# Causal masking of the attention scores moved from PE mask products to VectorE pre-fills of PSUM, with a new layout for the second score tile and matching semaphores

A Trainium2 kernel in raw Bass, reviewed for correctness before it was run.

## The reference

~~~python
import numpy as np
import jax
import jax.numpy as jnp
def _softmax(x, axis=-1):
    return jax.nn.softmax(x, axis=axis)
def _gelu(x):
    return jax.nn.gelu(x, approximate=True)
def _silu(x):
    return jax.nn.silu(x)
def _sigmoid(x):
    return jax.nn.sigmoid(x)
def _layernorm(x, axis=-1, eps=1e-05):
    m = jnp.mean(x, axis=axis, keepdims=True)
    v = jnp.var(x, axis=axis, keepdims=True)
    return (x - m) / jnp.sqrt(v + eps)
def _scatter_add(tgt, idx, src, axis=0):
    return tgt.at[idx].add(src)
def _segment_sum(src, seg, n):
    return jax.ops.segment_sum(src, seg, n)
kernel_name = 'mk_seq_preln_d1_jaxref_r8_38cda3'
def setup_inputs(seed: int=0):
    np.random.seed(seed)
    _w = jnp.asarray
    def _L0_attn_setup():
        import jax, jax.numpy as jnp
        import numpy as np
        HEADS, D_MODEL, D_V = (16, 128, 64)
        D_K = D_MODEL // HEADS
        key = jax.random.key(seed)
        k1, k2, k3, k4, k5 = jax.random.split(key, 5)
        B, T = (2, 256)
        s = 1.0 / np.sqrt(D_MODEL)
        return {'x': jax.random.normal(k1, (B, T, D_MODEL), dtype=jnp.float32), 'Wq': jax.random.normal(k2, (D_MODEL, HEADS * D_K), dtype=jnp.float32) * s, 'Wk': jax.random.normal(k3, (D_MODEL, HEADS * D_K), dtype=jnp.float32) * s, 'Wv': jax.random.normal(k4, (D_MODEL, HEADS * D_V), dtype=jnp.float32) * s, 'Wo': jax.random.normal(k5, (HEADS * D_V, D_MODEL), dtype=jnp.float32) * (1.0 / np.sqrt(HEADS * D_V))}
    _L0_attn_in = _L0_attn_setup()
    def _L0_ffn_setup():
        import jax, jax.numpy as jnp
        import numpy as np
        NUM_EXPERTS = 8
        EXPERT_CAPACITY = 2.0
        key = jax.random.key(seed)
        k1, k2, k3, k4 = jax.random.split(key, 4)
        B, T, C, H, E = (4, 512, 128, 512, NUM_EXPERTS)
        x = jax.random.normal(k1, (B, T, C), jnp.float32)
        gate_w = jax.random.normal(k2, (C, E), jnp.float32) * 0.02
        w1 = jax.random.normal(k3, (E, C, H), jnp.float32) * 0.02
        w2 = jax.random.normal(k4, (E, H, C), jnp.float32) * 0.02
        return {'x': x, 'gate_w': gate_w, 'w1': w1, 'w2': w2}
    _L0_ffn_in = _L0_ffn_setup()
    _d = {'L0_attn_x': _L0_attn_in['x'], 'L0_attn_Wq': _L0_attn_in['Wq'], 'L0_attn_Wk': _L0_attn_in['Wk'], 'L0_attn_Wv': _L0_attn_in['Wv'], 'L0_attn_Wo': _L0_attn_in['Wo'], 'L0_ffn_gate_w': _L0_ffn_in['gate_w'], 'L0_ffn_w1': _L0_ffn_in['w1'], 'L0_ffn_w2': _L0_ffn_in['w2']}
    _x0 = _d['L0_attn_x']
    _d['L0_attn_x'] = jax.random.normal(jax.random.fold_in(jax.random.key(seed), 1), (16, 256, 128), dtype=_x0.dtype)
    del _x0
    return _d
def reference(L0_attn_x, L0_attn_Wq, L0_attn_Wk, L0_attn_Wv, L0_attn_Wo, L0_ffn_gate_w, L0_ffn_w1, L0_ffn_w2):
    def _L0_attn_ref(x, Wq, Wk, Wv, Wo):
        import jax, jax.numpy as jnp
        import numpy as np
        HEADS, D_MODEL, D_V = (16, 128, 64)
        D_K = D_MODEL // HEADS
        B, T, _ = x.shape
        scale = jnp.asarray(np.sqrt(D_K), x.dtype)
        q = (x @ Wq).reshape(B, T, HEADS, D_K).transpose(0, 2, 1, 3)
        k = (x @ Wk).reshape(B, T, HEADS, D_K).transpose(0, 2, 1, 3)
        v = (x @ Wv).reshape(B, T, HEADS, D_V).transpose(0, 2, 1, 3)
        scores = jnp.einsum('bhqd,bhkd->bhqk', q, k) / scale
        causal = jnp.triu(jnp.ones((T, T), dtype=bool), k=1)
        scores = jnp.where(causal, jnp.asarray(-jnp.inf, scores.dtype), scores)
        attn = jax.nn.softmax(scores, axis=-1)
        ctx = jnp.einsum('bhqk,bhkd->bhqd', attn, v)
        out = ctx.transpose(0, 2, 1, 3).reshape(B, T, HEADS * D_V)
        return out @ Wo
    def _L0_ffn_ref(x, gate_w, w1, w2):
        import jax, jax.numpy as jnp
        import numpy as np
        NUM_EXPERTS = 8
        EXPERT_CAPACITY = 2.0
        B, T, C = x.shape
        E = gate_w.shape[1]
        cap = int(EXPERT_CAPACITY * T / E)
        scores = jnp.einsum('BTC,CE->BTE', x, gate_w)
        probs = jax.nn.softmax(scores, axis=-1)
        probs_et = jnp.transpose(probs, (0, 2, 1))
        top_p, top_idx = jax.lax.top_k(probs_et, cap)
        xin = jnp.take_along_axis(x[:, None, :, :], top_idx[..., None], axis=2)
        h = jax.nn.gelu(jnp.einsum('BElC,ECH->BElH', xin, w1), approximate=False)
        y = jnp.einsum('BElH,EHC->BElC', h, w2)
        y = y * top_p[..., None]
        b_idx = jnp.arange(B)[:, None, None]
        out = jnp.zeros((B, T, C), x.dtype).at[b_idx, top_idx].add(y)
        return out
    x = L0_attn_x
    x = x + _L0_attn_ref(_layernorm(x, axis=-1), L0_attn_Wq, L0_attn_Wk, L0_attn_Wv, L0_attn_Wo)
    x = x + _L0_ffn_ref(_layernorm(x, axis=-1), L0_ffn_gate_w, L0_ffn_w1, L0_ffn_w2)
    return x
_drawn_inputs = setup_inputs
def setup_inputs(seed=0):
    import zlib
    import numpy as np
    out = dict(_drawn_inputs(seed))
    spreads = {}
    factors = {'L0_ffn_gate_w': 5.358, 'L0_ffn_w1': 4.79, 'L0_ffn_w2': 4.711}
    for name, (base, spread) in spreads.items():
        noise = np.random.default_rng([zlib.crc32(name.encode()), seed]).standard_normal(out[name].shape)
        drawn = base * np.exp(spread * noise) if base else spread * noise
        out[name] = jnp.asarray(drawn.astype(out[name].dtype))
    for name, factor in factors.items():
        out[name] = (out[name] * factor).astype(out[name].dtype)
    return out
~~~

## The kernel before

This version passed the check below.

Parts that the change does not touch are left out, as marked.

~~~python
import numpy as np
import concourse.bass as bass
from concourse import mybir
from contextlib import ExitStack
F32 = mybir.dt.float32
F32R = mybir.dt.float32r
BF16 = mybir.dt.bfloat16
U32 = mybir.dt.uint32
ALU = mybir.AluOpType
ACT = mybir.ActivationFunctionType
AX = mybir.AxisListType
P = 128
B, T, D = 16, 256, 128
TB = T // P
H, DK, DV = 16, 8, 64
HG = 4
G = H // HG
ROWS = P // HG
HALF = P // 2
UNITS = B * G
E, FF = 8, 512
CAP = 2 * T // E
HC = FF // P
EPS = 1e-5
MASKED = -1e30
RING = 2
def has(index, n):
    return not isinstance(index, int) or 0 <= index < n
def await_count(engine, sem, count):
    if not isinstance(count, int) or count > 0:
        engine.wait_ge(sem, count)
def bcast(ap, axis, n):
    ap = ap.unsqueeze(axis)
    shape = list(ap.shape)
# ... lines 35 to 38 left out
def block_kernel(nc, x, w_q, w_k, w_v, w_o, gate_w, w1, w2, out):
    x_tiles = x.rearrange("b (t p) d -> p (b t) d", p=P)
    out_tiles = out.rearrange("b (t p) d -> p (b t) d", p=P)
    with ExitStack() as ctx:
        def sb(name, shape, dt=F32, scope=ctx):
            return scope.enter_context(nc.sbuf_tensor(name, shape, dt))
        def sem(name, scope=ctx):
            return scope.enter_context(nc.semaphore(name))
# ... lines 47 to 52 left out
        with nc.sbuf_tensor("k_diag_even", [P, G, HG, T], F32R) as k_diag_even:
# ... lines 54 to 60 left out
def attention(nc, x_tiles, w_q, w_k, w_v, w_o, gate_w, w1, w2,
              x_all, xg_hi, xg_lo, gate_logit, ident, w1_raw, w2_sb, k_diag_even, experts_loaded):
    with ExitStack() as ctx:
        def sb(name, shape, dt=F32):
            return ctx.enter_context(nc.sbuf_tensor(name, shape, dt))
        def ps(name, shape):
            return ctx.enter_context(nc.psum_tensor(name, shape, F32))
        def sem(name):
            return ctx.enter_context(nc.semaphore(name))
# ... lines 70 to 73 left out
        wv_hi = sb("wv_hi", [P, H * DV], F32R)
        wv_lo = sb("wv_lo", [P, H * DV], F32R)
        wo_sb = sb("wo_sb", [P, H * DV // P, D])
        gate_sb = sb("gate_sb", [P, E])
        ident_bf = sb("ident_bf", [P, P], BF16)
        causal = sb("causal", [P, P], BF16)
        half_rows = sb("half_rows", [P, 2, P], BF16)
        half_masks = sb("half_masks", [P, 2, HALF], BF16)
        causal_halves = sb("causal_halves", [P, 2, HALF], BF16)
        low_rows_of = sb("low_rows_of", [P, 2, P], BF16)
        neg_half = sb("neg_half", [P, TB])
        eps_sb = sb("eps_sb", [P, TB])
        holds_wait = sb("holds_wait", [P, 1])
        bn6 = sb("bn6", [P, TB, 6])
        mv1 = sb("mv1", [P, TB, 2])
        var1 = sb("var1", [P, TB])
# ... lines 90 to 102 left out
        qk_lo = sb("qk_lo", [P, 2, T], F32R)
        qT = [sb(f"qT{r}", [P, G, T], F32R) for r in range(RING)]
        k_diag = [k_diag_even, sb("k_diag_odd", [P, G, HG, T], F32R)]
        q_rows = nc.dram_tensor("q_rows", [H, 4, DK, T], F32).ap()
        k_rows = nc.dram_tensor("k_rows", [H, 4, DK, T], F32).ap()
        neg_max = sb("neg_max", [P, RING, 2, HG])
        sums = sb("sums", [P, RING, 2, HG])
        inv = sb("inv", [P, RING, 2, HG])
        prob = [sb(f"prob{r}", [P, HG * 3 * P]) for r in range(RING)]
        probn = [sb(f"probn{r}", [P, HG * 3 * P]) for r in range(RING)]
        probT = [sb(f"probT{r}", [P, HG * 3 * P]) for r in range(RING)]
        s0_ps = ps("s0_ps", [P, HG, P])
        s1_ps = ps("s1_ps", [P, HG, T])
        t_ps = [ps(f"t_ps{r}", [P, 512]) for r in range(RING)]
        ctx_ps = ps("ctx_ps", [P, 2, T])
        misc_ps = [ps(f"misc_ps{r}", [P, 512]) for r in range(RING)]
        XPARTS = (0, 1, 4, 8, 12, 16)
        x_loaded = [sem(f"x_loaded{i}") for i in range(len(XPARTS) - 1)]
        wqk_loaded = sem("wqk_loaded")
        wv_loaded = sem("wv_loaded")
        wo_loaded = sem("wo_loaded")
        consts = sem("consts")
        consts2 = sem("consts2")
        zeroed = sem("zeroed")
        halves = sem("halves")
        w_hi = sem("w_hi")
        w_lo = sem("w_lo")
        bn1_done = sem("bn1_done")
        stats1 = sem("stats1")
        var1_done = sem("var1_done")
        rstd1_done = sem("rstd1_done")
# ... lines 134 to 143 left out
        v_ready = sem("v_ready")
        s0_done = sem("s0_done")
        s1_done = sem("s1_done")
        max0 = sem("max0")
        max1 = sem("max1")
        exp0 = sem("exp0")
        exp1 = sem("exp1")
        inv0 = sem("inv0")
        inv1 = sem("inv1")
        normed = sem("normed")
        t_done = sem("t_done")
        t_act = sem("t_act")
        t_dve = sem("t_dve")
        ctx_done = sem("ctx_done")
# ... lines 158 to 171 left out
        QK_STORES = 16 * 8
        QK_LOADS = 16 * (1 + HG)
        Q_HI, Q_LO = (0, q_rows, (0, 1)), (0, q_rows, (2, 3))
        K_HI, K_LO = (1, k_rows, (0, 2)), (1, k_rows, (1, 3))
        def store_rows(engine, source, rows):
            w, to, copies = rows
            for copy in copies:
                engine.dma_start(to[:, copy, :, :], f32(source[:, w, :])).then_inc(qk_stored, 16)
        def batches(engine, batch):
            for b in range(-2, 4):
# ... lines 182 to 189 left out
        def _(sp):
# ... lines 191 to 200 left out
            for b in range(B):
# ... lines 202 to 214 left out
                sp.dma_start(f32(qT[b % RING][:, :, :]),
                             q_rows.rearrange("(j i) r d t -> (i r d) j t", j=G)).then_inc(qk_loaded, 16)
                for i in range(HG):
                    sp.dma_start(f32(k_diag[b % RING][i * ROWS:(i + 1) * ROWS, :, i, :]),
                                 k_rows.rearrange("(j i) r d t -> i (r d) j t", j=G)[i]).then_inc(qk_loaded, 16)
                if b == 0:
# ... lines 221 to 227 left out
        def _(pool):
            nc.gpsimd.memset(ident[:, :], 0.0).then_inc(consts, 1)
            nc.gpsimd.memset(ident_bf[:, :], 0.0).then_inc(consts, 1)
            nc.gpsimd.memset(causal[:, :], 0.0).then_inc(consts, 1)
            nc.gpsimd.memset(neg_half[:, :], -0.5)
            nc.gpsimd.memset(eps_sb[:, :], EPS).then_inc(consts, 1)
            pool.wait_ge(consts, 4)
            for m in (ident, ident_bf):
                nc.gpsimd.affine_select(out=m[:, :], in_=m[:, :], compare_op=ALU.not_equal, fill=1.0, base=0,
                                        pattern=[[-1, P]], channel_multiplier=1).then_inc(consts2, 1)
            nc.gpsimd.affine_select(out=causal[:, :], in_=causal[:, :], compare_op=ALU.is_ge, fill=MASKED,
                                    base=0, pattern=[[-1, P]], channel_multiplier=1).then_inc(consts2, 1)
            def zeros_and_masks():
                nc.gpsimd.memset(f32(k_diag[0][:, :, :, :]), 0.0).then_inc(zeroed, 1)
                nc.gpsimd.memset(causal_halves[:, :, :], 0.0).then_inc(consts, 1)
                nc.gpsimd.memset(low_rows_of[:, :, :], 0.0).then_inc(consts, 1)
                pool.wait_ge(consts, 6)
                pool.wait_ge(consts2, 3)
                nc.gpsimd.affine_select(out=causal_halves[:, :, :], in_=causal_halves[:, :, :], compare_op=ALU.is_ge,
                                        fill=MASKED, base=0, pattern=[[-HALF, 2], [-1, HALF]],
                                        channel_multiplier=1).then_inc(halves, 1)
                for a, base in ((0, -HALF), (1, HALF)):
                    nc.gpsimd.affine_select(out=low_rows_of[:, a, :], in_=low_rows_of[:, a, :], compare_op=ALU.not_equal,
                                            fill=1.0, base=base, pattern=[[-1, P]], channel_multiplier=1).then_inc(halves, 1)
                pool.wait_ge(halves, 3)
                lower, upper = slice(0, HALF), slice(HALF, P)
                for rows, a in ((lower, 0), (upper, 1)):
                    nc.gpsimd.tensor_copy(half_masks[rows, 0, :], causal_halves[rows, a, :])
                    nc.gpsimd.tensor_copy(half_masks[rows, 1, :], causal_halves[rows, a, :])
                nc.gpsimd.tensor_copy(half_rows[lower, 0, :], ident_bf[lower, :])
                nc.gpsimd.tensor_copy(half_rows[upper, 0, :], low_rows_of[upper, 0, :])
                nc.gpsimd.tensor_copy(half_rows[lower, 1, :], low_rows_of[lower, 1, :])
                nc.gpsimd.tensor_copy(half_rows[upper, 1, :], ident_bf[upper, :]).then_inc(halves, 1)
                pool.wait_ge(halves, 4)
                for at in (HALF - 1, P - 1):
                    nc.gpsimd.affine_select(out=half_masks[:, 1, :], in_=half_masks[:, 1, :], compare_op=ALU.not_equal,
                                            fill=MASKED, base=-at, pattern=[[0, HALF]], channel_multiplier=1).then_inc(halves, 1)
                    nc.gpsimd.affine_select(out=half_rows[:, 1, lower], in_=half_rows[:, 1, lower], compare_op=ALU.not_equal,
                                            fill=1.0, base=-at, pattern=[[0, HALF]], channel_multiplier=1).then_inc(halves, 1)
                    nc.gpsimd.affine_select(out=half_rows[:, 1, upper], in_=half_rows[:, 1, upper], compare_op=ALU.not_equal,
                                            fill=0.0, base=-at, pattern=[[0, HALF]], channel_multiplier=1).then_inc(halves, 1)
                    pool.wait_ge(halves, 7 if at < HALF else 10)
                nc.gpsimd.memset(f32(k_diag[1][:, :, :, :]), 0.0).then_inc(zeroed, 1)
            def batch(b, par):
                for j in range(G):
                    u, r = b * G + j, j % RING
                    if has(u, UNITS):
                        pool.wait_ge(inv0, u + 1)
                        await_count(pool, t_done, (u - 1) * 3)
                        nc.gpsimd.tensor_tensor(
                            probn[r][:, 0:HG * P].rearrange("p (i k) -> p i k", i=HG),
                            prob[r][:, 0:HG * P].rearrange("p (i k) -> p i k", i=HG),
                            bcast(inv[:, r, 0, :], 2, P), ALU.mult).then_inc(normed, 1)
                    if j == 1 and has(b + 2, B):
                        pool.wait_ge(stats1, b + 3)
                        nc.gpsimd.tensor_tensor(var1[:, :], mv1[:, :, 1], eps_sb[:, :], ALU.add).then_inc(var1_done, 1)
                        pool.wait_ge(var1_done, b + 3)
                        nc.gpsimd.tensor_tensor(rstd1[:, :], var1[:, :], neg_half[:, :], ALU.pow).then_inc(rstd1_done, 1)
                        if isinstance(b, int) and b == -2:
                            zeros_and_masks()
                    if j == 0 and has(b - 2, B):
                        pool.wait_ge(stats2, b - 1)
                        nc.gpsimd.tensor_tensor(var2[:, :], mv2[:, :, 1], eps_sb[:, :], ALU.add).then_inc(var2_done, 1)
                        pool.wait_ge(var2_done, b - 1)
                        nc.gpsimd.tensor_tensor(rstd2[:, :], var2[:, :], neg_half[:, :], ALU.pow).then_inc(rstd2_done, 1)
                    if has(u, UNITS):
                        pool.wait_ge(inv1, u + 1)
                        nc.gpsimd.tensor_tensor(
                            probn[r][:, HG * P:].rearrange("p (i k) -> p i k", i=HG),
                            prob[r][:, HG * P:].rearrange("p (i k) -> p i k", i=HG),
                            bcast(inv[:, r, 1, :], 2, T), ALU.mult).then_inc(normed, 1)
            batches(pool, batch)
        @block.scalar
        def _(act):
            act.wait_ge(wqk_loaded, 32)
            for w in range(2):
                nc.scalar.activation(wqk_hi[:, w, :], wqk_raw[:, w, :], ACT.Copy,
                                     scale=(DK ** -0.5 if w == 0 else 1.0)).then_inc(w_hi, 1)
            def exps(r, block_, scores, keys, first, done):
                for i in range(HG):
                    last = nc.scalar.activation(
                        prob[r][:, first + i * keys:first + (i + 1) * keys], scores[:, i, :], ACT.Exp,
                        bias=neg_max[:, r, block_, i:i + 1], accum_out=sums[:, r, block_, i:i + 1])
                last.then_inc(done, 1)
            def batch(b, par):
                for j in range(G):
                    u = b * G + j
                    r1, r2, rm = (j + 1) % RING, j % RING, (j + 1) % RING
                    if j == 3 and has(b + 2, B):
                        act.wait_ge(xT_done, b + 3)
                        nc.scalar.activation(xT_hi[par][:, :], misc_ps[0][:, 0:T], ACT.Copy).then_inc(xT_hi_done, 1)
                    if has(u + 1, UNITS):
                        act.wait_ge(max0, u + 2)
                        await_count(act, normed, u * 2)
                        exps(r1, 0, s0_ps, P, 0, exp0)
                    if has(u - 1, UNITS):
                        act.wait_ge(t_done, (u - 1) * 3 + 1)
                        await_count(act, ctx_done, u - 2)
                        nc.scalar.activation(probT[rm][:, 0:512], t_ps[rm][:, :], ACT.Copy).then_inc(t_act, 1)
                    if has(u + 1, UNITS):
                        act.wait_ge(max1, u + 2)
                        exps(r1, 1, s1_ps, T, HG * P, exp1)
                    if j == 3 and has(b + 2, B):
                        act.wait_ge(qk_done, b + 3)
                        await_count(act, qk_stored, QK_STORES * (b + 2))
                        nc.scalar.activation(qk_hi[:, :, :], misc_ps[1][:, :].rearrange("p (a t) -> p a t", a=2),
                                             ACT.Copy).then_inc(qk_hi_done, 1)
                        if isinstance(b, int) and b == -2:
                            act.wait_ge(qk_hi_done, 1)
                            store_rows(act, qk_hi, K_HI)
# ... lines 338 to 340 left out
                            store_rows(act, qk_lo, K_LO)
                    if has(u + 2, UNITS):
                        w, q = u + 2, (j + 2) % G
                        vb = par if j < 2 else 1 - par
                        act.wait_ge(v_done, w + 1)
                        await_count(act, ctx_done, w - q - G)
                        nc.scalar.activation(v_sb[vb][:, q % 2, (q // 2) * 512:(q // 2 + 1) * 512],
                                             misc_ps[0][:, :], ACT.Copy).then_inc(v_ready, 1)
                    if has(u - 1, UNITS):
                        act.wait_ge(t_done, (u - 1) * 3 + 2)
                        nc.scalar.activation(probT[rm][:, 512:1024], t_ps[1 - rm][:, :], ACT.Copy).then_inc(t_act, 1)
# ... lines 352 to 357 left out
        def _(dve):
# ... lines 359 to 379 left out
            def batch(b, par):
                for j in range(G):
                    u = b * G + j
                    r1, r2, rm = (j + 1) % RING, j % RING, (j + 1) % RING
                    if has(u + 1, UNITS):
                        dve.wait_ge(s1_done, u + 2)
                        nc.vector.tensor_reduce(out=neg_max[:, r1, 1, :], in_=s1_ps[:, :, :], axis=AX.X,
                                                op=ALU.max, negate=True).then_inc(max1, 1)
                    if j == 0 and has(b - 3, B):
                        dve.wait_ge(gate_done, b - 2)
                        nc.vector.tensor_copy(gate_logit[:, bass.ds((b - 3) * TB, TB), :],
                                              misc_ps[0][:, 0:TB * E].rearrange("p (t e) -> p t e", t=TB)).then_inc(gate_ready, 1)
                    if j == 2 and has(b - 2, B):
# ... lines 393 to 399 left out
                    if j == 3 and has(b - 1, B):
                        tiles = bass.ds((b - 1) * TB, TB)
                        dve.wait_ge(wo_done, b)
                        nc.vector.tensor_tensor(x_all[:, tiles, :], misc_ps[1][:, 0:T].rearrange("p (t d) -> p t d", t=TB),
                                                x_all[:, tiles, :], ALU.add).then_inc(x1_ready, 1)
                    if has(u + 1, UNITS):
                        dve.wait_ge(exp0, u + 2)
                        nc.vector.reciprocal(inv[:, r1, 0, :], sums[:, r1, 0, :]).then_inc(inv0, 1)
                    if j == 0 and has(b + 2, B):
                        if isinstance(b, int) and b < 0:
                            dve.wait_ge(x_loaded[b + 2], 16)
                        if isinstance(b, int) and b == 2:
                            for i in range(2, len(XPARTS) - 1):
                                dve.wait_ge(x_loaded[i], 16)
                        norm_stats(lambda tb: x_all[:, (b + 2) * TB + tb, :], bn6, mv1, bn1_done, b + 3, stats1)
                    if j == 1 and has(b - 2, B):
                        dve.wait_ge(rstd2_done, b - 1)
                        await_count(dve, x2T_done, b - 2)
                        await_count(dve, xg_lo_done, b - 2)
                        norm(xn2, lambda tb: x_all[:, (b - 2) * TB + tb, :], mv2, rstd2, xn2_ready)
                    if j == 1 and isinstance(b, int) and b == -2:
                        split_qk_weights()
                    if j == 2 and has(b + 2, B):
                        dve.wait_ge(rstd1_done, b + 3)
                        await_count(dve, xT_done, b + 2)
                        norm(xn1, lambda tb: x_all[:, (b + 2) * TB + tb, :], mv1, rstd1, xn1_ready)
                    if j == 3 and has(b - 2, B):
                        dve.wait_ge(xg_hi_done, b - 1)
                        tiles = bass.ds((b - 2) * TB, TB)
                        nc.vector.tensor_tensor(xg_lo[:, tiles, :], xn2[:, :, :], f32(xg_hi[:, tiles, :]),
                                                ALU.subtract).then_inc(xg_lo_done, 1)
                    if j == 3 and has(b - 1, B):
                        dve.wait_ge(x1_ready, b)
                        await_count(dve, rstd2_done, b - 1)
                        norm_stats(lambda tb: x_all[:, (b - 1) * TB + tb, :], bn6b, mv2, bn2_done, b, stats2)
                    if has(u - 2, UNITS):
                        cb = par if j >= 2 else 1 - par
                        g = (j - 2) % G
                        dve.wait_ge(ctx_done, u - 1)
                        await_count(dve, wo_done, b - 1 if j >= 2 else b - 2)
                        nc.vector.tensor_copy(ctxT[cb][:, 2 * g:2 * g + 2, :], ctx_ps[:, :, :]).then_inc(ctx_ready, 1)
                    if has(u - 1, UNITS):
                        dve.wait_ge(t_done, (u - 1) * 3 + 3)
                        await_count(dve, ctx_done, u - 2)
                        nc.vector.tensor_copy(probT[rm][:, 1024:1536], t_ps[rm][:, :]).then_inc(t_dve, 1)
                    if has(u + 2, UNITS):
                        dve.wait_ge(s0_done, u + 3)
                        nc.vector.tensor_reduce(out=neg_max[:, r2, 0, :], in_=s0_ps[:, :, :], axis=AX.X,
                                                op=ALU.max, negate=True).then_inc(max0, 1)
                    if j == 3 and has(b + 2, B):
                        dve.wait_ge(qk_hi_done, b + 3)
                        nc.vector.tensor_tensor(qk_lo[:, :, :], misc_ps[1][:, :].rearrange("p (a t) -> p a t", a=2),
                                                f32(qk_hi[:, :, :]), ALU.subtract).then_inc(qk_lo_done, 1)
                        if isinstance(b, int) and b == -2:
                            dve.wait_ge(w_hi, 3)
                            nc.vector.tensor_tensor(wv_lo[:, :], wv_raw[:, :], f32(wv_hi[:, :]), ALU.subtract).then_inc(w_lo, 1)
                    if has(u + 1, UNITS):
                        dve.wait_ge(exp1, u + 2)
                        nc.vector.reciprocal(inv[:, r1, 1, :], sums[:, r1, 1, :]).then_inc(inv1, 1)
            batches(dve, batch)
        @block.tensor
        def _(pe):
            pe.wait_ge(consts2, 3)
            def split_product(out_, w_h, w_l, x_h, x_l):
                nc.tensor.matmul(out_, w_h, x_h, start=True, stop=False)
                nc.tensor.matmul(out_, w_h, x_l, start=False, stop=False)
                return nc.tensor.matmul(out_, w_l, x_h, start=False, stop=True)
            def wo_product(to, context, tb):
                chunks = H * DV // P
                for c in range(chunks):
                    last = nc.tensor.matmul(to[:, tb * D:(tb + 1) * D], context[:, c, tb * P:(tb + 1) * P],
                                            wo_sb[:, c, :], start=(c == 0), stop=(c == chunks - 1))
                return last
            def batch(b, par):
                for j in range(G):
                    u = b * G + j
                    r1, r2, rm = (j + 1) % RING, j % RING, (j + 1) % RING
                    if has(u + 1, UNITS):
                        q, kb = (j + 1) % G, par if j < 3 else 1 - par
                        if isinstance(u, int) and u == -1:
                            pe.wait_ge(halves, 10)
                        await_count(pe, exp1, u + 1)
                        tiles = ((slice(0, HALF), 0), (slice(HALF, P), 2))
                        for rows, i in tiles:
                            nc.tensor.matmul(s1_ps[:, i:i + 2, :], qT[kb][rows, q, P:T], k_diag[kb][rows, q, i:i + 2, :],
                                             start=True, stop=False, skip_group_check=True)
                        for half in range(2):
                            cols = slice(P + half * HALF, P + (half + 1) * HALF)
                            for rows, i in tiles:
                                last = nc.tensor.matmul(s1_ps[:, i:i + 2, cols], half_rows[rows, half, :],
                                                        bcast(half_masks[rows, half, :], 1, 2),
                                                        start=False, stop=(half == 1), skip_group_check=True)
                        last.then_inc(s1_done, 1)
                    if j == 3 and has(b - 1, B):
                        wo_product(misc_ps[1], ctxT[1 - par], 1).then_inc(wo_done, 1)
                    if has(u - 1, UNITS):
                        w = u - 1
                        pe.wait_ge(normed, w * 2 + 2)
                        q0 = probn[rm][:, 0:HG * P].rearrange("p (i k) -> p i k", i=HG)
                        q1 = probn[rm][:, HG * P:].rearrange("p (i k) -> p i k", i=HG)
                        for f in range(2):
                            await_count(pe, *((t_act, w * 2) if f == 0 else (t_dve, w)))
                            t = t_ps[rm if f == 0 else 1 - rm][:, :].rearrange("p (i q) -> p i q", i=2)
                            for i in range(2):
                                nc.tensor.transpose(t[:, i, 0:P], q0[:, 2 * f + i, :], ident[:, :])
                                last = nc.tensor.transpose(t[:, i, P:T], q1[:, 2 * f + i, 0:P], ident[:, :])
                            last.then_inc(t_done, 1)
                    if has(u - 2, UNITS):
                        w, g = u - 2, (j - 2) % G
                        vb = par if j >= 2 else 1 - par
                        pe.wait_ge(t_act, w * 2 + 2)
                        pe.wait_ge(t_dve, w + 1)
# ... lines 512 to 525 left out
                    if j == 3 and has(b + 2, B):
# ... lines 527 to 529 left out
                        pe.wait_ge(xT_ready, b + 3)
                        await_count(pe, x1_ready, b if has(b - 1, B) else 0)
                        for w in range(2):
                            last = split_product(misc_ps[1][:, w * T:(w + 1) * T], wqk_hi[:, w, :], wqk_lo[:, w, :],
                                                 xT_hi[par][:, :], xT_lo[par][:, :])
                        last.then_inc(qk_done, 1)
                    if has(u + 2, UNITS):
                        w, q = u + 2, (j + 2) % G
                        xb = par if j < 2 else 1 - par
                        if isinstance(u, int) and u == -2:
                            pe.wait_ge(w_hi, 3)
                            pe.wait_ge(w_lo, 3)
                        await_count(pe, v_ready, w)
                        if j == 0:
                            await_count(pe, gate_ready, b - 2 if has(b - 3, B) else 0)
                        toks = slice((q % 2) * P, (q % 2 + 1) * P)
                        cols = slice((q // 2) * 512, (q // 2 + 1) * 512)
                        split_product(misc_ps[0][:, :], xT_hi[xb][:, toks], xT_lo[xb][:, toks],
                                      wv_hi[:, cols], wv_lo[:, cols]).then_inc(v_done, 1)
                    if has(u - 1, UNITS):
                        w = u - 1
                        pe.wait_ge(t_act, w * 2 + 1)
                        t = t_ps[rm][:, :].rearrange("p (i q) -> p i q", i=HG)
                        for i in range(HG):
                            last = nc.tensor.transpose(t[:, i, :], q1[:, i, P:T], ident[:, :])
                        last.then_inc(t_done, 1)
                    if has(u + 2, UNITS):
                        q, kb = (j + 2) % G, par if j < 2 else 1 - par
                        if j == 2:
                            pe.wait_ge(qk_loaded, QK_LOADS * (b + 2))
                        await_count(pe, exp0, u + 2)
                        nc.tensor.matmul(s0_ps[:, :, :], qT[kb][:, q, 0:P], k_diag[kb][:, q, :, 0:P], start=True, stop=False)
                        nc.tensor.matmul(s0_ps[:, :, :], ident_bf[:, :], bcast(causal[:, :], 1, HG),
                                         start=False, stop=True).then_inc(s0_done, 1)
                    extra = misc_ps[1]
                    if j == 1 and has(b - 2, B):
                        pe.wait_ge(xn2_ready, b - 1)
                        await_count(pe, qk_lo_done, b + 2 if has(b + 1, B) else B)
                        for tb in range(TB):
                            last = nc.tensor.transpose(extra[:, tb * P:(tb + 1) * P], xn2[:, tb, :], ident[:, :])
                        last.then_inc(x2T_done, 1)
                    if j == 2 and has(b - 1, B):
                        pe.wait_ge(ctx_ready, b * G)
                        await_count(pe, x2T_ready, b - 1)
                        await_count(pe, qk_lo_done, b + 2 if has(b + 1, B) else B)
                        if isinstance(b, int) and b == 1:
                            pe.wait_ge(wo_loaded, 32)
                        wo_product(extra, ctxT[1 - par], 0)
                    if j == 2 and has(b + 2, B):
                        pe.wait_ge(xn1_ready, b + 3)
                        await_count(pe, v_ready, u + 3)
                        for tb in range(TB):
                            last = nc.tensor.transpose(misc_ps[0][:, tb * P:(tb + 1) * P], xn1[:, tb, :], ident[:, :])
                        last.then_inc(xT_done, 1)
                    if j == 3 and has(b - 2, B):
                        pe.wait_ge(x2T_ready, b - 1)
                        pe.wait_ge(v_ready, u + 3 if has(u + 2, UNITS) else UNITS)
                        for tb in range(TB):
                            last = nc.tensor.matmul(misc_ps[0][:, tb * E:(tb + 1) * E], xn2T[:, tb * P:(tb + 1) * P],
# ... lines 589 to 591 left out
def experts(nc, out_tiles, x_all, xg_hi, xg_lo, gate_logit, ident, w1_raw, w2_sb, experts_loaded):
    with ExitStack() as ctx:
        def sb(name, shape, dt=F32):
            return ctx.enter_context(nc.sbuf_tensor(name, shape, dt))
        def ps(name, shape):
            return ctx.enter_context(nc.psum_tensor(name, shape, F32))
        def sem(name):
            return ctx.enter_context(nc.semaphore(name))
        TILES = B * TB
        EP = E // 2
        QB = 4
        LB = 2
        LOADS = B // LB
        STEPS = range(-4, B + 2)
        LAST = B - QB
# ... lines 607 to 632 left out
        tok_rows = nc.dram_tensor("tok_rows", [P, CAP], BF16).ap()
# ... lines 634 to 676 left out
        def _(sp):
# ... lines 678 to 681 left out
            for i in range(LOADS):
                await_count(sp, pick_ready, (i - 1) * LB)
                sp.dma_start(toks[i % RING][:, :, :],
                             bcast(rows[i * LB:(i + 1) * LB, :], 0, P)).then_inc(toks_loaded[i], 16)
            with sp.Fori(0, B) as b:
                sp.wait_ge(out_ready, b + 1)
                sp.dma_start(out_tiles[:, bass.ds(b * TB, TB), :], x_all[:, bass.ds(b * TB, TB), :]).then_inc(stored, 16)
            sp.wait_ge(stored, 16 * B)
        @block.gpsimd
        def _(pool):
            nc.gpsimd.iota(tok_no[:, :], pattern=[[P, TB]], base=0, channel_multiplier=1,
                           allow_small_or_imprecise_dtypes=True).then_inc(numbered, 1)
            nc.gpsimd.iota(col_no[:, :], pattern=[[1, T]], base=0, channel_multiplier=0,
                           allow_small_or_imprecise_dtypes=True).then_inc(numbered, 1)
            pool.wait_ge(experts_loaded, 32)
            for ep in range(EP):
                pair = slice(2 * ep, 2 * ep + 2)
                pool.wait_ge(w1_hi_done, ep + 1)
                nc.gpsimd.tensor_tensor(w1_lo[:, pair, :], w1_raw[:, pair, :], f32(w1_hi[:, pair, :]),
                                        ALU.subtract).then_inc(w1_ready, 1)
            for m in range(B):
                parts = y_parts[m // QB % RING]
                pool.wait_ge(y_hi_ready, m + 1)
                nc.gpsimd.tensor_tensor(parts[:, :, m % EP, 1, :], y_sb[m % RING][:, :, :],
                                        f32(parts[:, :, m % EP, 0, :]), ALU.subtract).then_inc(y_lo_ready, 1)
        @block.scalar
        def _(act):
            act.wait_ge(route, 2)
            nc.scalar.activation(shifted[:, :, :], shifted[:, :, :], ACT.Exp).then_inc(weight_done, 1)
            act.wait_ge(experts_loaded, 32)
            for ep in range(EP):
# ... lines 713 to 740 left out
        def _(dve):
            nc.vector.tensor_reduce(out=neg_top[:, :], in_=gate_logit[:, :, :], axis=AX.X, op=ALU.max,
                                    negate=True).then_inc(route, 1)
            dve.wait_ge(route, 1)
            nc.vector.tensor_tensor(shifted[:, :, :], gate_logit[:, :, :], bcast(neg_top[:, :], 2, E),
                                    ALU.add).then_inc(route, 1)
            dve.wait_ge(weight_done, 1)
            nc.vector.tensor_reduce(out=total[:, :], in_=shifted[:, :, :], axis=AX.X, op=ALU.add).then_inc(route, 1)
            dve.wait_ge(route, 3)
            nc.vector.reciprocal(inv_total[:, :], total[:, :]).then_inc(route, 1)
            dve.wait_ge(route, 4)
            for tb in range(TB):
# ... lines 753 to 768 left out
            at = top_at[:, :, :].rearrange("p k s -> p (k s)")
            nc.vector.tensor_copy(tok_row[:, :], at).then_inc(row_ready, 1)
            nc.vector.tensor_copy(tok_twice[:, :, :], bcast(at, 1, 2)).then_inc(twice_ready, 1)
            nc.vector.tensor_copy(prob_twice[:, :, :],
                                  bcast(top8[:, :, :].rearrange("p k s -> p (k s)"), 1, 2)).then_inc(twice_ready, 1)
            dve.wait_ge(twiceT_done, 1)
            for to, source in ((slot_tok, h_ps[1][:, 0, 0:P]), (slot_prob, h_ps[1][:, 0, P:2 * P])):
                by_pair = source.rearrange("p (b ep h) -> p h ep b", b=B, h=2)
                for half in range(2):
                    rows = slice(half * CAP, (half + 1) * CAP)
                    nc.vector.tensor_copy(to[rows, :, :], by_pair[rows, half, :, :]).then_inc(slots_ready, 1)
            dve.wait_ge(numbered, 2)
            def picks(b):
# ... lines 782 to 908 left out
INPUTS = ["L0_attn_x", "L0_attn_Wq", "L0_attn_Wk", "L0_attn_Wv", "L0_attn_Wo",
          "L0_ffn_gate_w", "L0_ffn_w1", "L0_ffn_w2"]
def kernel(**inputs):
# ... lines 912 to 915 left out
    for name in INPUTS:
        a = np.ascontiguousarray(inputs[name])
        arrays[f"in_{name}"] = a
        aps.append(nc.dram_tensor(f"in_{name}", a.shape, mybir.dt.from_np(a.dtype), kind="ExternalInput").ap())
    result = nc.dram_tensor("out_0", [B, T, D], F32, kind="ExternalOutput").ap()
# ... lines 921 to 924 left out
~~~

## The change

The change takes the causal-mask products off TensorE. VectorE writes the mask into the score banks as soon as the previous unit's exponentials have read them, and the QK product then accumulates on top with `start=False`. The second query tile's scores are laid out as [key block, head, key], so the masked diagonal block fills one bank and the unmasked block the other. One identity-times-mask product per masked bank, on the first unit only, sets the written-bits, and the half-array mask tables and their `halves` semaphore are removed.

~~~diff
--- before.py
+++ after.py
@@ -76,12 +76,8 @@
         wo_sb = sb("wo_sb", [P, H * DV // P, D])
         gate_sb = sb("gate_sb", [P, E])
         ident_bf = sb("ident_bf", [P, P], BF16)
         causal = sb("causal", [P, P], BF16)
-        half_rows = sb("half_rows", [P, 2, P], BF16)
-        half_masks = sb("half_masks", [P, 2, HALF], BF16)
-        causal_halves = sb("causal_halves", [P, 2, HALF], BF16)
-        low_rows_of = sb("low_rows_of", [P, 2, P], BF16)
         neg_half = sb("neg_half", [P, TB])
         eps_sb = sb("eps_sb", [P, TB])
         holds_wait = sb("holds_wait", [P, 1])
         bn6 = sb("bn6", [P, TB, 6])
@@ -111,9 +107,9 @@
         prob = [sb(f"prob{r}", [P, HG * 3 * P]) for r in range(RING)]
         probn = [sb(f"probn{r}", [P, HG * 3 * P]) for r in range(RING)]
         probT = [sb(f"probT{r}", [P, HG * 3 * P]) for r in range(RING)]
         s0_ps = ps("s0_ps", [P, HG, P])
-        s1_ps = ps("s1_ps", [P, HG, T])
+        s1_ps = ps("s1_ps", [P, 2, HG, P])
         t_ps = [ps(f"t_ps{r}", [P, 512]) for r in range(RING)]
         ctx_ps = ps("ctx_ps", [P, 2, T])
         misc_ps = [ps(f"misc_ps{r}", [P, 512]) for r in range(RING)]
         XPARTS = (0, 1, 4, 8, 12, 16)
@@ -123,9 +119,8 @@
         wo_loaded = sem("wo_loaded")
         consts = sem("consts")
         consts2 = sem("consts2")
         zeroed = sem("zeroed")
-        halves = sem("halves")
         w_hi = sem("w_hi")
         w_lo = sem("w_lo")
         bn1_done = sem("bn1_done")
         stats1 = sem("stats1")
@@ -147,8 +142,10 @@
         max0 = sem("max0")
         max1 = sem("max1")
         exp0 = sem("exp0")
         exp1 = sem("exp1")
+        filled0 = sem("filled0")
+        filled1 = sem("filled1")
         inv0 = sem("inv0")
         inv1 = sem("inv1")
         normed = sem("normed")
         t_done = sem("t_done")
@@ -236,38 +233,10 @@
                 nc.gpsimd.affine_select(out=m[:, :], in_=m[:, :], compare_op=ALU.not_equal, fill=1.0, base=0,
                                         pattern=[[-1, P]], channel_multiplier=1).then_inc(consts2, 1)
             nc.gpsimd.affine_select(out=causal[:, :], in_=causal[:, :], compare_op=ALU.is_ge, fill=MASKED,
                                     base=0, pattern=[[-1, P]], channel_multiplier=1).then_inc(consts2, 1)
-            def zeros_and_masks():
+            def zero_keys():
                 nc.gpsimd.memset(f32(k_diag[0][:, :, :, :]), 0.0).then_inc(zeroed, 1)
-                nc.gpsimd.memset(causal_halves[:, :, :], 0.0).then_inc(consts, 1)
-                nc.gpsimd.memset(low_rows_of[:, :, :], 0.0).then_inc(consts, 1)
-                pool.wait_ge(consts, 6)
-                pool.wait_ge(consts2, 3)
-                nc.gpsimd.affine_select(out=causal_halves[:, :, :], in_=causal_halves[:, :, :], compare_op=ALU.is_ge,
-                                        fill=MASKED, base=0, pattern=[[-HALF, 2], [-1, HALF]],
-                                        channel_multiplier=1).then_inc(halves, 1)
-                for a, base in ((0, -HALF), (1, HALF)):
-                    nc.gpsimd.affine_select(out=low_rows_of[:, a, :], in_=low_rows_of[:, a, :], compare_op=ALU.not_equal,
-                                            fill=1.0, base=base, pattern=[[-1, P]], channel_multiplier=1).then_inc(halves, 1)
-                pool.wait_ge(halves, 3)
-                lower, upper = slice(0, HALF), slice(HALF, P)
-                for rows, a in ((lower, 0), (upper, 1)):
-                    nc.gpsimd.tensor_copy(half_masks[rows, 0, :], causal_halves[rows, a, :])
-                    nc.gpsimd.tensor_copy(half_masks[rows, 1, :], causal_halves[rows, a, :])
-                nc.gpsimd.tensor_copy(half_rows[lower, 0, :], ident_bf[lower, :])
-                nc.gpsimd.tensor_copy(half_rows[upper, 0, :], low_rows_of[upper, 0, :])
-                nc.gpsimd.tensor_copy(half_rows[lower, 1, :], low_rows_of[lower, 1, :])
-                nc.gpsimd.tensor_copy(half_rows[upper, 1, :], ident_bf[upper, :]).then_inc(halves, 1)
-                pool.wait_ge(halves, 4)
-                for at in (HALF - 1, P - 1):
-                    nc.gpsimd.affine_select(out=half_masks[:, 1, :], in_=half_masks[:, 1, :], compare_op=ALU.not_equal,
-                                            fill=MASKED, base=-at, pattern=[[0, HALF]], channel_multiplier=1).then_inc(halves, 1)
-                    nc.gpsimd.affine_select(out=half_rows[:, 1, lower], in_=half_rows[:, 1, lower], compare_op=ALU.not_equal,
-                                            fill=1.0, base=-at, pattern=[[0, HALF]], channel_multiplier=1).then_inc(halves, 1)
-                    nc.gpsimd.affine_select(out=half_rows[:, 1, upper], in_=half_rows[:, 1, upper], compare_op=ALU.not_equal,
-                                            fill=0.0, base=-at, pattern=[[0, HALF]], channel_multiplier=1).then_inc(halves, 1)
-                    pool.wait_ge(halves, 7 if at < HALF else 10)
                 nc.gpsimd.memset(f32(k_diag[1][:, :, :, :]), 0.0).then_inc(zeroed, 1)
             def batch(b, par):
                 for j in range(G):
                     u, r = b * G + j, j % RING
@@ -283,9 +252,9 @@
                         nc.gpsimd.tensor_tensor(var1[:, :], mv1[:, :, 1], eps_sb[:, :], ALU.add).then_inc(var1_done, 1)
                         pool.wait_ge(var1_done, b + 3)
                         nc.gpsimd.tensor_tensor(rstd1[:, :], var1[:, :], neg_half[:, :], ALU.pow).then_inc(rstd1_done, 1)
                         if isinstance(b, int) and b == -2:
-                            zeros_and_masks()
+                            zero_keys()
                     if j == 0 and has(b - 2, B):
                         pool.wait_ge(stats2, b - 1)
                         nc.gpsimd.tensor_tensor(var2[:, :], mv2[:, :, 1], eps_sb[:, :], ALU.add).then_inc(var2_done, 1)
                         pool.wait_ge(var2_done, b - 1)
@@ -304,10 +273,11 @@
                 nc.scalar.activation(wqk_hi[:, w, :], wqk_raw[:, w, :], ACT.Copy,
                                      scale=(DK ** -0.5 if w == 0 else 1.0)).then_inc(w_hi, 1)
             def exps(r, block_, scores, keys, first, done):
                 for i in range(HG):
+                    to = prob[r][:, first + i * keys:first + (i + 1) * keys]
                     last = nc.scalar.activation(
-                        prob[r][:, first + i * keys:first + (i + 1) * keys], scores[:, i, :], ACT.Exp,
+                        to if keys == P else to.rearrange("p (k t) -> p k t", k=2), scores(i), ACT.Exp,
                         bias=neg_max[:, r, block_, i:i + 1], accum_out=sums[:, r, block_, i:i + 1])
                 last.then_inc(done, 1)
             def batch(b, par):
                 for j in range(G):
@@ -318,16 +288,16 @@
                         nc.scalar.activation(xT_hi[par][:, :], misc_ps[0][:, 0:T], ACT.Copy).then_inc(xT_hi_done, 1)
                     if has(u + 1, UNITS):
                         act.wait_ge(max0, u + 2)
                         await_count(act, normed, u * 2)
-                        exps(r1, 0, s0_ps, P, 0, exp0)
+                        exps(r1, 0, lambda i: s0_ps[:, i, :], P, 0, exp0)
                     if has(u - 1, UNITS):
                         act.wait_ge(t_done, (u - 1) * 3 + 1)
                         await_count(act, ctx_done, u - 2)
                         nc.scalar.activation(probT[rm][:, 0:512], t_ps[rm][:, :], ACT.Copy).then_inc(t_act, 1)
                     if has(u + 1, UNITS):
                         act.wait_ge(max1, u + 2)
-                        exps(r1, 1, s1_ps, T, HG * P, exp1)
+                        exps(r1, 1, lambda i: s1_ps[:, :, i, :], T, HG * P, exp1)
                     if j == 3 and has(b + 2, B):
                         act.wait_ge(qk_done, b + 3)
                         await_count(act, qk_stored, QK_STORES * (b + 2))
                         nc.scalar.activation(qk_hi[:, :, :], misc_ps[1][:, :].rearrange("p (a t) -> p a t", a=2),
@@ -382,9 +352,9 @@
                     u = b * G + j
                     r1, r2, rm = (j + 1) % RING, j % RING, (j + 1) % RING
                     if has(u + 1, UNITS):
                         dve.wait_ge(s1_done, u + 2)
-                        nc.vector.tensor_reduce(out=neg_max[:, r1, 1, :], in_=s1_ps[:, :, :], axis=AX.X,
+                        nc.vector.tensor_reduce(out=neg_max[:, r1, 1, :], in_=s1_ps[:, :, :, :].rearrange("p k i t -> p i k t"), axis=AX.XY,
                                                 op=ALU.max, negate=True).then_inc(max1, 1)
                     if j == 0 and has(b - 3, B):
                         dve.wait_ge(gate_done, b - 2)
                         nc.vector.tensor_copy(gate_logit[:, bass.ds((b - 3) * TB, TB), :],
@@ -404,8 +374,10 @@
                                                 x_all[:, tiles, :], ALU.add).then_inc(x1_ready, 1)
                     if has(u + 1, UNITS):
                         dve.wait_ge(exp0, u + 2)
                         nc.vector.reciprocal(inv[:, r1, 0, :], sums[:, r1, 0, :]).then_inc(inv0, 1)
+                    if has(u + 2, UNITS) and has(u + 1, UNITS):
+                        nc.vector.tensor_copy(s0_ps[:, :, :], bcast(causal[:, :], 1, HG)).then_inc(filled0, 1)
                     if j == 0 and has(b + 2, B):
                         if isinstance(b, int) and b < 0:
                             dve.wait_ge(x_loaded[b + 2], 16)
                         if isinstance(b, int) and b == 2:
@@ -441,8 +413,13 @@
                     if has(u - 1, UNITS):
                         dve.wait_ge(t_done, (u - 1) * 3 + 3)
                         await_count(dve, ctx_done, u - 2)
                         nc.vector.tensor_copy(probT[rm][:, 1024:1536], t_ps[rm][:, :]).then_inc(t_dve, 1)
+                    if has(u + 1, UNITS):
+                        dve.wait_ge(exp1, u + 2)
+                        if has(u + 2, UNITS):
+                            nc.vector.tensor_copy(s1_ps[:, 1, :, :], bcast(causal[:, :], 1, HG)).then_inc(filled1, 1)
+                        nc.vector.reciprocal(inv[:, r1, 1, :], sums[:, r1, 1, :]).then_inc(inv1, 1)
                     if has(u + 2, UNITS):
                         dve.wait_ge(s0_done, u + 3)
                         nc.vector.tensor_reduce(out=neg_max[:, r2, 0, :], in_=s0_ps[:, :, :], axis=AX.X,
                                                 op=ALU.max, negate=True).then_inc(max0, 1)
@@ -452,11 +429,8 @@
                                                 f32(qk_hi[:, :, :]), ALU.subtract).then_inc(qk_lo_done, 1)
                         if isinstance(b, int) and b == -2:
                             dve.wait_ge(w_hi, 3)
                             nc.vector.tensor_tensor(wv_lo[:, :], wv_raw[:, :], f32(wv_hi[:, :]), ALU.subtract).then_inc(w_lo, 1)
-                    if has(u + 1, UNITS):
-                        dve.wait_ge(exp1, u + 2)
-                        nc.vector.reciprocal(inv[:, r1, 1, :], sums[:, r1, 1, :]).then_inc(inv1, 1)
             batches(dve, batch)
         @block.tensor
         def _(pe):
             pe.wait_ge(consts2, 3)
@@ -475,21 +449,17 @@
                     u = b * G + j
                     r1, r2, rm = (j + 1) % RING, j % RING, (j + 1) % RING
                     if has(u + 1, UNITS):
                         q, kb = (j + 1) % G, par if j < 3 else 1 - par
+                        await_count(pe, filled1, u + 1)
                         if isinstance(u, int) and u == -1:
-                            pe.wait_ge(halves, 10)
-                        await_count(pe, exp1, u + 1)
-                        tiles = ((slice(0, HALF), 0), (slice(HALF, P), 2))
-                        for rows, i in tiles:
-                            nc.tensor.matmul(s1_ps[:, i:i + 2, :], qT[kb][rows, q, P:T], k_diag[kb][rows, q, i:i + 2, :],
-                                             start=True, stop=False, skip_group_check=True)
-                        for half in range(2):
-                            cols = slice(P + half * HALF, P + (half + 1) * HALF)
-                            for rows, i in tiles:
-                                last = nc.tensor.matmul(s1_ps[:, i:i + 2, cols], half_rows[rows, half, :],
-                                                        bcast(half_masks[rows, half, :], 1, 2),
-                                                        start=False, stop=(half == 1), skip_group_check=True)
+                            nc.tensor.matmul(s1_ps[:, 1, :, :], ident_bf[:, :], bcast(causal[:, :], 1, HG), start=True, stop=True)
+                        lower, upper = (slice(0, HALF), slice(0, 2)), (slice(HALF, P), slice(2, HG))
+                        for (rows, heads), own in ((lower, True), (upper, False), (lower, False), (upper, True)):
+                            keys = slice(P, T) if own else slice(0, P)
+                            last = nc.tensor.matmul(s1_ps[:, int(own), heads, :], qT[kb][rows, q, P:T],
+                                                    k_diag[kb][rows, q, heads, keys],
+                                                    start=(not own and heads == upper[1]), stop=True, skip_group_check=True)
                         last.then_inc(s1_done, 1)
                     if j == 3 and has(b - 1, B):
                         wo_product(misc_ps[1], ctxT[1 - par], 1).then_inc(wo_done, 1)
                     if has(u - 1, UNITS):
@@ -556,12 +526,13 @@
                     if has(u + 2, UNITS):
                         q, kb = (j + 2) % G, par if j < 2 else 1 - par
                         if j == 2:
                             pe.wait_ge(qk_loaded, QK_LOADS * (b + 2))
-                        await_count(pe, exp0, u + 2)
-                        nc.tensor.matmul(s0_ps[:, :, :], qT[kb][:, q, 0:P], k_diag[kb][:, q, :, 0:P], start=True, stop=False)
-                        nc.tensor.matmul(s0_ps[:, :, :], ident_bf[:, :], bcast(causal[:, :], 1, HG),
-                                         start=False, stop=True).then_inc(s0_done, 1)
+                        await_count(pe, filled0, u + 2)
+                        if isinstance(u, int) and u == -2:
+                            nc.tensor.matmul(s0_ps[:, :, :], ident_bf[:, :], bcast(causal[:, :], 1, HG), start=True, stop=True)
+                        nc.tensor.matmul(s0_ps[:, :, :], qT[kb][:, q, 0:P], k_diag[kb][:, q, :, 0:P], start=False, stop=True,
+                                         skip_group_check=True).then_inc(s0_done, 1)
                     extra = misc_ps[1]
                     if j == 1 and has(b - 2, B):
                         pe.wait_ge(xn2_ready, b - 1)
                         await_count(pe, qk_lo_done, b + 2 if has(b + 1, B) else B)
~~~

## The check

The check is the build for the chip, then a run in the instruction-level simulator with its race detector on. The run must end, and the outputs must be finite and agree with the reference within bounds. The ways it can end:

A. it passes
B. a data race: two accesses to the same memory (SBUF, PSUM or DRAM) that nothing orders, a PSUM bank conflict among them
C. a semaphore race: a wait that different increments can meet, or an increment or clear that is not ordered with a wait and can change what the wait sees
D. deadlock or hang: instructions wait on each other for ever, whether the build finds the cycle, the simulator stops, or the run times out
E. NaN or inf turns up in an output or on the way
F. wrong values: finite, but they differ from the reference by more than the check allows
G. a read of memory that was never written or still holds another tile's data, or an access out of bounds
H. the build refuses the kernel: no space, an operand or instruction that the hardware rules do not allow, or a check of the builder such as low-precision accumulation
I. the chip stops the program with an error

## The review, before the run

**Written-bits, s0.** `s0_ps` is 4×128 fp32, exactly one bank. The eight banks divide 1+2+1+1+1+1+1 over the PSUM tensors, so nothing shares it. At `u == -2` the mask product with `start=True` sets every bit. Every later s0 product is `start=False`, so the bits are never cleared. The Trainium skill's page on PSUM says VectorE writes leave the bits alone and that a matmul without the first flag adds where the bit is set. The fill is therefore added to, not overwritten.

**Written-bits, s1.** Bank 1 (`s1_ps[:, 1]`) is seeded once at `u == -1`, and both `own` products use `start=False`. In bank 0 the first product is (upper, False), the only one with `start=True`. It clears the whole bank, so (lower, False) finds clear bits on heads 0–1 and overwrites. Stale or never-written data in bank 0 cannot leak in. `skip_group_check=True` covers the products with no open group.

**filled0 counts.** VectorE fills when both u+1 and u+2 exist, so the first fill is at u=-1 and the count after trip u is u+2. PE waits `filled0, u + 2`, which is no wait at u=-2 and 1 at u=-1. The fill follows `dve.wait_ge(exp0, u + 2)`, when ScalarE has finished reading unit u+1. VectorE's own reduce of that unit precedes it through `max0`.

**filled1 counts.** The fill at trip u brings the count to u+2, and PE waits u+1 on trip u, which is the fill of trip u-1. The last wait, at u=UNITS-2, needs 63. The last fill, at u=UNITS-3, gives 63. Bank 0 is not filled, but PE's overwrite is still ordered after ScalarE's read, because `filled1` follows `exp1`. Each new semaphore has one incrementing engine.

**Deadlock.** The `exp1` wait now stands before `s0_done`. On trip u, `exp1` needs `max0` from trip u-1, `max1` from the top of this trip, and the first `t_done`. None of these needs VectorE's later steps. PE's s0 needs `filled0`, which comes before the norm work. VectorE's earlier waits on `gate_done` and `wo_done` are met by PE work ahead of that s0 product.

**Constants.** VectorE reads `causal` only after `exp0` or `exp1`, which trace back to PE's `consts2` wait. Removing the `halves` wait loses no ordering for `k_diag`. The first s0 product already ran before that wait, relying on `qk_loaded`.

**inv and sums.** ScalarE waits for `normed` ≥ 2u before the exponentials, so the earlier `inv1` write still follows Pool's read of that ring slot.

**Layout.** `s1_ps[:, :, i, :]` is [P, 2, 128] and `to` is split the same way, so `prob` keeps column i·256+k·128+t. The reduce over "p i k t" with `AX.XY` gives [P, HG]. The accumulator sums both key blocks, provided it runs over all free dims. Rows 0–63 of `k_diag` carry heads 0–1 and rows 64–127 heads 2–3, so the head slices lose no terms.

**Numerics.** Unmasked entries start at 0. Masked entries stay near -1e30 and exponentiate to 0. The fill writes fp32 to PSUM, which is legal.

**Least trust.** This is the order of the four s1 products: lower→bank 1, upper→bank 0, lower→bank 0, upper→bank 1. Previously the lower row tile always wrote bank 0 and the upper always bank 1. Now the second and third products are different row tiles writing one bank back to back. The Trainium skill's page on PSUM says such writes collide if concurrent. The third must wait for its row group, but the second starts a few nanoseconds after the first, so a short overlap on silicon is conceivable. Their columns are disjoint (heads 2–3 against 0–1) and both are on one in-order engine. A detector working from cross-engine ordering sees no unordered pair; one that models row-tile bank overlap would object.

Chances: A 61%, B 21%, C 1%, D 3%, E 1%, F 6%, G 2%, H 4%, I 1%.

Forecast: A.

## The result

The version failed with a data race.

~~~text
PsumBankConflict: PSUM bank conflict (core 0): PE WRITE(s1_ps) and the earlier PE WRITE(s1_ps) both use PSUM bank 1, partitions 0-31, and nothing orders them: the earlier instruction is PE instruction #18 and engine PE is only synchronized with PE instructions through #11. PSUM collision: two Tensor Engine matmuls from different row tiles (stationary operands at SBUF partitions 64 and 0, tiling mode 64x128) write the same PSUM bank quadrant (partitions 0-127 and 0-127) without ordering. The PE array runs different row tiles of one tiling mode concurrently; on trn2 this is NRT error 1004 (PSUM_COLLISION) at 4 or more fp32 columns per matmul and silently wrong sums at 1-2 columns. Order the two with a semaphore wait, or put them on different banks. (neuron-cc's scheduler fences such pairs, in a pass concourse does not run; Tile serializes the accesses to each PSUM bank.)
Prior Instruction I-2488 :  PE Matmult out=[dt.float32@s1_ps_set+256:[[1024, 128], [1, 256]]] in=[dt.float32r@k_diag_even_set+262656:[[4096, 64], [256, 2], [1, 128]], dt.float32r@qT0_set+65664:[[1024, 64], [1, 128]]] start_tensor_calc=True stop_tensor_calc=True tile_size=(64, 128) tile_position=(64, 0) 
Current Instruction I-2489 :  PE Matmult out=[dt.float32@s1_ps_set:[[1024, 128], [1, 256]]] in=[dt.float32r@k_diag_even_set:[[4096, 64], [256, 2], [1, 128]], dt.float32r@qT0_set+128:[[1024, 64], [1, 128]]] start_tensor_calc=False stop_tensor_calc=True tile_size=(64, 128) tile_position=(0, 0) 
~~~

## The repair

A later version passed the same check. Against the failing version:

~~~diff
--- before.py
+++ after.py
@@ -444,27 +444,25 @@
                     last = nc.tensor.matmul(to[:, tb * D:(tb + 1) * D], context[:, c, tb * P:(tb + 1) * P],
                                             wo_sb[:, c, :], start=(c == 0), stop=(c == chunks - 1))
                 return last
             def batch(b, par):
                 for j in range(G):
                     u = b * G + j
                     r1, r2, rm = (j + 1) % RING, j % RING, (j + 1) % RING
                     if has(u + 1, UNITS):
                         q, kb = (j + 1) % G, par if j < 3 else 1 - par
+                        await_count(pe, exp1, u + 1)
+                        nc.tensor.matmul(s1_ps[:, 0, :, :], qT[kb][:, q, P:T], k_diag[kb][:, q, :, 0:P], start=True, stop=True)
                         await_count(pe, filled1, u + 1)
                         if isinstance(u, int) and u == -1:
                             nc.tensor.matmul(s1_ps[:, 1, :, :], ident_bf[:, :], bcast(causal[:, :], 1, HG), start=True, stop=True)
-                        lower, upper = (slice(0, HALF), slice(0, 2)), (slice(HALF, P), slice(2, HG))
-                        for (rows, heads), own in ((lower, True), (upper, False), (lower, False), (upper, True)):
-                            keys = slice(P, T) if own else slice(0, P)
-                            last = nc.tensor.matmul(s1_ps[:, int(own), heads, :], qT[kb][rows, q, P:T],
-                                                    k_diag[kb][rows, q, heads, keys],
-                                                    start=(not own and heads == upper[1]), stop=True, skip_group_check=True)
+                        last = nc.tensor.matmul(s1_ps[:, 1, :, :], qT[kb][:, q, P:T], k_diag[kb][:, q, :, P:T],
+                                                start=False, stop=True, skip_group_check=True)
                         last.then_inc(s1_done, 1)
                     if j == 3 and has(b - 1, B):
                         wo_product(misc_ps[1], ctxT[1 - par], 1).then_inc(wo_done, 1)
                     if has(u - 1, UNITS):
                         w = u - 1
                         pe.wait_ge(normed, w * 2 + 2)
                         q0 = probn[rm][:, 0:HG * P].rearrange("p (i k) -> p i k", i=HG)
                         q1 = probn[rm][:, HG * P:].rearrange("p (i k) -> p i k", i=HG)
                         for f in range(2):
~~~

## Which parts matter

Each of these was run through the same check:

- only the part of the repair at lines 453 to 453 (from `await_count(pe, filled1, u + 1)`) of the failing version: failed with a data race, as before
- only the part of the repair at lines 456 to 461 (from `lower, upper = (slice(0, HALF), slice(0, 2)), (slice(HALF, P), slice(2`) of the failing version: read memory that it had not written, or went out of bounds ("RuntimeError: Attempt to read data for psum tensor s1_ps (id: 2) accessed memory that's partially uninitialized")

## Why

The fault is in the four s1 products. The loop runs `((lower, True), (upper, False), (lower, False), (upper, True))`. `lower` contracts rows 0–63 and `upper` contracts rows 64–127, so these are the two row tiles of a 64×128 tiling.

The new layout is `s1_ps = ps("s1_ps", [P, 2, HG, P])`. Index 1 chooses the key block, and one key block of all four heads is 4×128 = 512 fp32, exactly one bank. Each bank now holds heads 0–1, which come from the lower tile, and heads 2–3, which come from the upper tile. Both row tiles therefore write both banks.

The message names the second and third products:
- I-2488 writes `s1_ps_set+256`, which is key block 0, heads 2–3. Its `k_diag` offset 262656 is 64×4096 + 512: row 64, q = 0, head 2, key 0. It sits at `tile_position=(64, 0)` with start set. This is (upper, False).
- I-2489 writes `s1_ps_set` at offset 0, which is key block 0, heads 0–1, from row 0. It sits at `tile_position=(0, 0)` with start clear. This is (lower, False).

q = 0 in the even buffers is what u = -1 gives (b = -1, j = 3), the first trip that executes this code. `s0_ps` fills one bank ahead of `s1_ps`, which agrees with the tool's "bank 1" being key block 0.

No wait stands between the two products. `filled1` is awaited before all four, so it orders nothing among them. Being issued in order by one engine does not count as ordering here, because the array runs different row tiles concurrently. Disjoint columns do not help either, since the conflict is per bank and quadrant and both products cover partitions 0–127.

The old code did not have this pair. With [P, HG, T], two heads filled one bank. The lower tile always wrote `s1_ps[:, 0:2]`, the upper tile always wrote `s1_ps[:, 2:4]`, and the mask products kept the same split.

The repair replaces the four half-array products with two full-array ones, one per bank, each contracting all 128 rows against `k_diag[kb][:, q, :, ...]`. The buffer is zeroed outside each head's own rows, so the extra rows add zeros. The s0 product already contracts all 128 rows this way. No two row tiles remain among the s1 products to collide, so this is a cure and does not merely quiet the checker.

The part runs show what each edit does:
- The edit at line 453 adds the `exp1` wait and the full product for bank 0. Alone it leaves the four row-tiled products in place, and the run still fails with a data race.
- The edit at lines 456–461 removes the row-tiled products but brings only the bank 1 product. Alone it leaves key block 0 unwritten. The run reports a partially uninitialized read of `s1_ps`, and the first reader in the chain is VectorE's `tensor_reduce`, ahead of the `max1` wait.

Both edits are needed: the second removes the conflict, and the first supplies the bank 0 scores that go with it.

The `exp1` wait is not the cure. It is required only because the bank 0 product now stands ahead of the `filled1` wait, and it orders that overwrite after ScalarE's reads. Both full products placed after `filled1`, with no `exp1` wait, should also remove the race (not run). So might a semaphore wait between products of different row tiles, as the message suggests (not run).

The evidence does not settle whether the checker would also report the first and fourth products, which write `s1_ps[:, 1]` (key block 1) from different row tiles. The run stopped at the earlier pair. The pre-fills, the written-bits scheme of the two masked banks and the `filled0` and `filled1` counts stay in the version that passed.

## On a chip

Probably harmful on a chip too: the Trainium skill's page on PSUM states that two TensorE writes from different row tiles of one tiling mode into one bank and quadrant raise error 1004 at four or more fp32 columns, and these products write 256. That this particular pair overlaps in time on silicon is not shown.

## The review in hindsight

The review named the right place and cause: "the second and third products are different row tiles writing one bank back to back." It also noted that the old code kept one bank per row tile. It then gave B 21% and chose A.

The step that went wrong is the weighing of "Their columns are disjoint (heads 2–3 against 0–1) and both are on one in-order engine. A detector working from cross-engine ordering sees no unordered pair; one that models row-tile bank overlap would object." It saw both possibilities and, without support, gave more weight to a detector that looks only across engines. The review had itself just granted that such writes collide if concurrent, that the second product starts a few nanoseconds after the first, and that a short overlap on silicon was conceivable. Disjoint columns are no defence against a conflict counted per bank and quadrant.

The code showed the unordered pair before any run. `rows` alternates between `lower` and `upper`, the bank is `int(own)`, the second and third entries share `own = False`, and no wait stands between them. A PSUM bank conflict was also listed explicitly under B.

The review's other findings, on written-bits, counts, layout and deadlock, agree with the repaired version passing, except that the clear-then-overwrite order in bank 0 of `s1_ps`, the ordering of that bank's overwrite through `filled1` and the half-row head slices are gone from that version and so are not tested by it.

## What to carry to other kernels

When a PSUM layout changes under matmuls that use part of the array's rows, list for each bank which row tiles write it. Two row tiles of one tiling mode in one bank and quadrant need a semaphore wait or an explicit drain between them, or different banks; program order on TensorE and disjoint columns are not enough. Where the operand is already zero outside each block, one full-row product per bank leaves no second row tile there; check that the other operand's extra rows are written and finite. When several products become fewer, check that every bank still has a writer, as the uninitialized read from half of this repair shows.
